# A change to a kernel

A Trainium2 kernel in raw Bass. Each change is traced through the code before it is run; then its result is given, and at the end why.

## The inputs

From the reference program:

~~~python
kernel_name = 'mk_prb_d1_jaxref_r8_989fe9'
_drawn_inputs = setup_inputs
def setup_inputs(seed: int=0):
    np.random.seed(seed)
    _w = jnp.asarray
    def _L0_attn_setup():
        import jax, jax.numpy as jnp
        import numpy as np
        H = 16
        TOPK_RATIO = 0.05
        LN_EPS = 1e-05
        def _layernorm(t, gamma, beta):
            mu = t.mean(-1, keepdims=True)
            var = t.var(-1, keepdims=True)
            return (t - mu) * jax.lax.rsqrt(var + LN_EPS) * gamma + beta
        key = jax.random.key(seed)
        ks = jax.random.split(key, 4)
        B, N, C = (2, 256, 128)
        x = jax.random.normal(ks[0], (B, N, C), dtype=jnp.float32)
        Wqkv = jax.random.normal(ks[1], (3 * C, C), dtype=jnp.float32) * (1.0 / np.sqrt(C))
        Wproj = jax.random.normal(ks[2], (C, C), dtype=jnp.float32) * (1.0 / np.sqrt(C))
        return {'x': x, 'Wqkv': Wqkv, 'bqkv': jnp.zeros((3 * C,), jnp.float32), 'q_gamma': jnp.ones((C // H,), jnp.float32), 'q_beta': jnp.zeros((C // H,), jnp.float32), 'k_gamma': jnp.ones((C // H,), jnp.float32), 'k_beta': jnp.zeros((C // H,), jnp.float32), 'alpha': jnp.full((H,), 0.5, jnp.float32), 'Wproj': Wproj, 'bproj': jnp.zeros((C,), jnp.float32)}
    _L0_attn_in = _L0_attn_setup()
    def _L0_ffn_setup():
        import jax, jax.numpy as jnp
        import numpy as np
        NUM_OPS, B, T, D = (8, 8, 64, 128)
        key = jax.random.key(seed)
        k1, k2, k3, k4 = jax.random.split(key, 4)
        x = jax.random.normal(k1, (B, T, D), dtype=jnp.float32)
        W = jax.random.normal(k2, (NUM_OPS, D, D), dtype=jnp.float32) * 0.02
        b = jnp.zeros((NUM_OPS, D), dtype=jnp.float32)
        logits = 0.001 * jax.random.normal(k3, (NUM_OPS,), dtype=jnp.float32)
        u = jax.random.uniform(k4, (NUM_OPS,), dtype=jnp.float32, minval=1e-06, maxval=1.0 - 1e-06)
        return {'x': x, 'W': W, 'b': b, 'logits': logits, 'u': u}
    _L0_ffn_in = _L0_ffn_setup()
    _d = {'L0_attn_x': _L0_attn_in['x'], 'L0_attn_Wqkv': _L0_attn_in['Wqkv'], 'L0_attn_bqkv': _L0_attn_in['bqkv'], 'L0_attn_q_gamma': _L0_attn_in['q_gamma'], 'L0_attn_q_beta': _L0_attn_in['q_beta'], 'L0_attn_k_gamma': _L0_attn_in['k_gamma'], 'L0_attn_k_beta': _L0_attn_in['k_beta'], 'L0_attn_alpha': _L0_attn_in['alpha'], 'L0_attn_Wproj': _L0_attn_in['Wproj'], 'L0_attn_bproj': _L0_attn_in['bproj'], 'L0_ffn_W': _L0_ffn_in['W'], 'L0_ffn_b': _L0_ffn_in['b'], 'L0_ffn_logits': _L0_ffn_in['logits'], 'L0_ffn_u': _L0_ffn_in['u']}
    _x0 = _d['L0_attn_x']
    _d['L0_attn_x'] = jax.random.normal(jax.random.fold_in(jax.random.key(seed), 1), (32, 256, 128), dtype=_x0.dtype)
    del _x0
    return _d
def setup_inputs(seed=0):
    import zlib
    import numpy as np
    out = dict(_drawn_inputs(seed))
    spreads = {'L0_attn_bqkv': (0.0, 0.1),
     'L0_attn_q_gamma': (1.0, 0.2),
     'L0_attn_q_beta': (0.0, 0.1),
     'L0_attn_k_gamma': (1.0, 0.2),
     'L0_attn_k_beta': (0.0, 0.8),
     'L0_attn_alpha': (0.5, 0.6),
     'L0_attn_bproj': (0.0, 0.1),
     'L0_ffn_b': (0.0, 0.1)}
    factors = {}
    for name, (base, spread) in spreads.items():
        noise = np.random.default_rng([zlib.crc32(name.encode()), seed]).standard_normal(out[name].shape)
        drawn = base * np.exp(spread * noise) if base else spread * noise
        out[name] = jnp.asarray(drawn.astype(out[name].dtype))
    for name, factor in factors.items():
        out[name] = (out[name] * factor).astype(out[name].dtype)
    return out
~~~

## The kernel

This version passes the check below. Parts that the changes do not touch are left out, as marked.

~~~python
from contextlib import ExitStack
import numpy as np
import concourse.bass as bass
from concourse import mybir
F32 = mybir.dt.float32
BF16 = mybir.dt.bfloat16
ALU = mybir.AluOpType
ACT = mybir.ActivationFunctionType
AX_X = mybir.AxisListType.X
P = 128
H = 16
D = 8
C = H * D
N = 256
NT = N // P
TOPK = max(1, int(N * 0.05))
LN_EPS = 1e-5
SUM_EPS = 1e-8
SHARE_MIN = 1e-20
Z_EPS = 1e-6
SIDE_SCALE = float(np.float32(D) ** -0.25)
UNITS = H // 2
TILES = 4
QUADS = H // 4
VW = 32
VA = D + 1
REMOVED = -1.0
HUGE = float(2 ** 40)
PARTS = 3
SLOTS = [(0, 0), (0, 1), (0, 2), (1, 0), (1, 1), (1, 2), (2, 0), (2, 1)]
SLOTS_OF = ((slice(0, 3), slice(3, 6), slice(6, 8)), (slice(0, 8, 3), slice(1, 8, 3), slice(2, 8, 3)))
ROWS = len(SLOTS) * D
POOL_TILES = (3, 3, 3, 3, 4, 3, 3, 3)
POOL_SUM = sum(POOL_TILES)
POOL_UPTO = tuple(sum(POOL_TILES[:v]) for v in range(UNITS + 1))
RING = 8
FIRST = 4
XRING = 4
STEPS = 5
GROUPS = 2 * NT * H
def wait(engine, semaphore, value):
    if isinstance(value, int) and value <= 0:
        return None
    return engine.wait_ge(semaphore, value)
def wait_alone(engine, semaphore, value, passed):
    w = wait(engine, semaphore, value)
    if w is not None:
        w.then_inc(passed, 1)
def build(nc, x, Wqkv, bqkv, q_gamma, q_beta, k_gamma, k_beta, alpha, Wproj, bproj, W, bW, logits, u, y):
    B = x.shape[0]
    OPS = W.shape[0]
    assert x.shape[1:] == (N, C) and 2 * ROWS == P
    for side in range(2):
        for p in range(PARTS):
            assert [parts[side] for parts in SLOTS[SLOTS_OF[side][p]]] == [p] * sum(parts[side] == p for parts in SLOTS)
    scratch = nc.dram_tensor("part_slots", (2, H * ROWS, N), BF16, kind="Internal").ap()
    x_t = x.rearrange("b (t p) c -> b p t c", p=P)
    y_t = y.rearrange("b (t p) c -> b p t c", p=P)
    def exists(batch):
        return not isinstance(batch, int) or 0 <= batch < B
    with ExitStack() as ctx:
        def sb(name, shape, dt=F32):
            return ctx.enter_context(nc.sbuf_tensor(name, shape, dt))
        def ps(name, shape, dt=F32):
            return ctx.enter_context(nc.psum_tensor(name, shape, dt))
        def sem(name):
            return ctx.enter_context(nc.semaphore(name))
        ident = sb("ident", [P, P])
        minus_huge = sb("minus_huge", [P, P], BF16)
        minus_one = sb("minus_one", [P, P], BF16)
        gather = sb("gather", [P, 4 * VA])
        eps_ident = sb("eps_ident", [P, P])
# ... lines 73 to 78 left out
        w_proj = sb("w_proj", [P, C])
# ... lines 80 to 85 left out
        w_sel = sb("w_sel", [P, C])
        b_sel = sb("b_sel", [PARTS, C])
        ones3 = sb("ones3", [PARTS, P], BF16)
        bias3 = sb("bias3", [PARTS, 4 * C], BF16)
# ... lines 90 to 105 left out
        xnT = sb("xnT", [P, XRING, N])
# ... lines 107 to 122 left out
        v_aug = sb("v_aug", [P, 2, NT, H, VW])
# ... lines 124 to 126 left out
        over_log = sb("over_log", [P, 3 * NT * H])
        over_rec = sb("over_rec", [P, 3 * NT * H])
        sums_sb, lin_raw = over[:, 0:NT * H], over[:, NT * H:2 * NT * H]
        k_sum = over[:, 2 * NT * H:, D]
        sums_rec, lin_rec, k_rec = (over_rec[:, i * NT * H:(i + 1) * NT * H] for i in range(3))
        lin = sb("lin", [P, 2, NT, C])
        x_res = sb("x_res", [P, NT, C])
        top = sb("top", [P, 2, TILES, 9])
        drop = sb("drop", [P, 2, TILES, 9])
        e8 = sb("e8", [P, 2, TILES, 8])
        next8 = sb("next8", [P, RING, TILES, 8])
        rest = sb("rest", [P, TILES, N])
        e = sb("e", [P, RING, TILES, N])
        gap = sb("gap", [P, 2, TILES, N], BF16)
        below = sb("below", [P, RING, TILES, N], BF16)
        kept = sb("kept", [P, 4, 2, NT, N])
        z = sb("z", [P, 2, NT, H])
        oT = sb("oT", [P, 2, QUADS // 2, 2, N])
        o_sparse = sb("o_sparse", [P, NT, C])
        osT = sb("osT", [P, N])
        out_sb = sb("out_sb", [P, NT, C])
        score_ps = ps("score_ps", [P, 2, 2, NT, N])
        turn_ps = ps("turn_ps", [P, 2, NT, N])
        pv_ps = ps("pv_ps", [P, 512])
        work_ps = ps("work_ps", [P, 512])
        names = """wqk_loaded wvp_loaded bq_loaded gb_loaded gate_loaded ops_loaded even_x_loaded odd_x_loaded res_loaded y_stored
            pool_const pool_step gather_ready ident_ready setup_p setup_q gate_step
            wqk_copied w_vpT wvp_copied wqk_ready bqk_ready gb_ready gate_diff gate_logs mix_ready wv_ready bv_ready head_ready bout_ready
            scores_ready top_ready rest_ready next_ready drop_ready e8_ready waits_passed
            exp_done gap_step below_pool below_act turn_ready turn_copied pv_ready pv_copied
            x_stats x_mean rsqrt_step rsqrt_ready newton xn_ready
            w_xT xT_copied w_qk_ready sq_ready sq_step raw_ready ss_ready
            n_step qkn_ready w_qkT w_rest part_ready slots_written first_loaded slots_loaded
            dmax_ready dsub_ready dexp_ready ksum_step ksum_ready over_logs over_ready feat_ready
            w_v_ready v_copied w_kv kv_ready w_qfT qfT_copied w_lin lin_copied lin_ready
            w_turn sums_copied eps_ready osp_ready w_osT osT_copied w_out y_ready""".split()
        s = {n: sem(n) for n in names}
        x_loaded = (s["even_x_loaded"], s["odd_x_loaded"])
        block = ctx.enter_context(nc.Block())
        def iterations(engine, body):
            for it in range(-2, B + 2):
                body(it, it % 2, it % XRING)
        @block.sync
        def _(sp):
            sp.dma_start(x_sb[:, 0], x_t[0]).then_inc(x_loaded[0], 16)
            sp.dma_start(b_row[:, :], bqkv.partition_broadcast(PARTS)).then_inc(s["bq_loaded"], 16)
            sp.dma_start(mix[:, 0, :], alpha.partition_broadcast(P)).then_inc(s["gate_loaded"], 16)
            sp.dma_start(gate[:, 0, :], logits.partition_broadcast(P)).then_inc(s["gate_loaded"], 16)
            sp.dma_start(gate[:, 1, :], u.partition_broadcast(P)).then_inc(s["gate_loaded"], 16)
            sp.dma_start(w_in[:, 2, :], Wqkv[2 * P:3 * P]).then_inc(s["wvp_loaded"], 16)
            sp.dma_start(w_in[:, 3, :], Wproj).then_inc(s["wvp_loaded"], 16)
            sp.dma_start(x_sb[:, 1], x_t[1]).then_inc(x_loaded[1], 16)
            for i, (g_in, b_in) in enumerate(((q_gamma, q_beta), (k_gamma, k_beta))):
                sp.dma_start(gamma_in[:, i, :], g_in.partition_broadcast(P)).then_inc(s["gb_loaded"], 16)
                sp.dma_start(beta_in[:, i, :], b_in.partition_broadcast(P)).then_inc(s["gb_loaded"], 16)
            sp.dma_start(w_ops[:, :, :], W.rearrange("o d e -> d o e")).then_inc(s["ops_loaded"], 16)
            sp.dma_start(b_ops[:, :, :], bW.partition_broadcast(PARTS)).then_inc(s["ops_loaded"], 16)
            sp.dma_start(b_out[:, :], bproj.partition_broadcast(PARTS)).then_inc(s["ops_loaded"], 16)
            def store(it):
                if exists(it - 2):
                    wait_alone(sp, s["y_ready"], it - 1, s["waits_passed"])
                    sp.dma_start(y_t[it - 2], out_sb[:]).then_inc(s["y_stored"], 16)
            def body(it, par, xr):
                nxt = 1 - par
                if exists(it + 3) and not (isinstance(it, int) and it < -1):
                    wait_alone(sp, s["xn_ready"], NT * (it + 2), s["waits_passed"])
                    sp.dma_start(x_sb[:, nxt], x_t[it + 3]).then_inc(x_loaded[nxt], 16)
                if exists(it - 2):
                    wait_alone(sp, s["y_ready"], it - 2, s["waits_passed"])
                    sp.dma_start(x_res[:], x_t[it - 2]).then_inc(s["res_loaded"], 16)
                if exists(it + 1):
                    wait_alone(sp, s["first_loaded"], 32 * (it + 1), s["waits_passed"])
                    wait_alone(sp, s["slots_loaded"], 32 * (it + 1), s["waits_passed"])
                    for p in range(PARTS):
                        wait_alone(sp, s["part_ready"], PARTS * (it + 1) + p + 1, s["waits_passed"])
                        for side in range(2):
                            slots = SLOTS_OF[side][p]
                            n = len(range(len(SLOTS))[slots])
                            dst = scratch[side].rearrange("(c s) n -> c s n", c=C)[:, slots]
                            sp.dma_start(dst, part[:, p, side, :].unsqueeze(1).to_broadcast([P, n, N])).then_inc(
                                s["slots_written"], 16)
                    wait_alone(sp, s["slots_written"], 16 * 2 * PARTS * (it + 2), s["waits_passed"])
                    wait_alone(sp, s["scores_ready"], UNITS * it, s["waits_passed"])
                    for units, loaded in ((slice(0, FIRST), "first_loaded"), (slice(FIRST, UNITS), "slots_loaded")):
                        for side, dst in enumerate((q_slots, k_slots)):
                            sp.dma_start(dst[:, nxt, units],
                                         scratch[side].rearrange("(g p) n -> p g n", p=P)[:, units]).then_inc(
                                             s[loaded], 16)
                store(it)
            iterations(sp, body)
            sp.wait_ge(s["y_stored"], 16 * B)
        @block.gpsimd
        def _(pool):
            def select(out, op, fill, base_, pattern, mult, n):
                pool.wait_ge(s["pool_step"], n)
                return nc.gpsimd.affine_select(out=out, in_=out, compare_op=op, fill=fill, base=base_,
                                               pattern=pattern, channel_multiplier=mult)
            nc.gpsimd.memset(ident[:], 0.0).then_inc(s["pool_step"], 1)
            select(ident[:], ALU.not_equal, 1.0, 0, [[-1, P]], 1, 1).then_inc(s["ident_ready"], 1)
            nc.gpsimd.memset(minus_huge[:], 0.0).then_inc(s["pool_step"], 1)
            nc.gpsimd.memset(own_head[:], 1.0).then_inc(s["pool_step"], 1)
            nc.gpsimd.memset(ones_row[:], 1.0).then_inc(s["pool_const"], 1)
            nc.gpsimd.memset(ones3[:], 1.0).then_inc(s["gather_ready"], 1)
            nc.gpsimd.memset(v_aug[:], 0.0).then_inc(s["pool_step"], 1)
            select(minus_huge[:], ALU.not_equal, -HUGE, 0, [[-1, P]], 1, 4).then_inc(s["pool_const"], 1)
            select(own_head[:], ALU.is_ge, 0.0, 0, [[-D, H], [0, VA]], 1, 4).then_inc(s["pool_step"], 1)
            select(own_head[:], ALU.is_ge, 0.0, D - 1, [[D, H], [0, VA]], -1, 5).then_inc(s["pool_const"], 1)
            for par in range(2):
                nc.gpsimd.memset(v_aug[:, par, :, :, D:VA], 1.0).then_inc(s["pool_const"], 1)
            nc.gpsimd.memset(top[:], 0.0).then_inc(s["pool_const"], 1)
            nc.gpsimd.memset(eps_row[:], 0.0).then_inc(s["pool_step"], 1)
            pool.wait_ge(s["pool_step"], 6)
            nc.gpsimd.memset(eps_row[:, :, D:VA], Z_EPS).then_inc(s["pool_const"], 1)
            nc.gpsimd.memset(gather[:], 0.0).then_inc(s["pool_step"], 1)
            nc.gpsimd.memset(minus_one[:], 0.0).then_inc(s["pool_step"], 1)
            used = gather[:].rearrange("p (j e) -> p j e", e=VA)
            select(used, ALU.not_equal, 1.0, 0, [[-VW, 4], [-1, VA]], 1, 7).then_inc(s["gather_ready"], 1)
            select(minus_one[:], ALU.not_equal, -1.0, 0, [[-1, P]], 1, 8).then_inc(s["gather_ready"], 1)
            pool.wait_ge(s["pool_const"], 7)
            gb = gamma[:].rearrange("p a h d -> p (a h d)")
            bb = beta[:].rearrange("p a h d -> p (a h d)")
            def halves(ap):
                return ap.rearrange("p (t f) -> p t f", t=NT)
            def heads(ap):
                return ap.rearrange("p (g d) -> p g d", d=D)
            def spread(ap):
                return ap.unsqueeze(2).to_broadcast([P, NT * 2 * H, D])
            def refine(it):
                lo = 0 if exists(it + 1) else GROUPS
                hi = GROUPS + NT if exists(it + 2) else GROUPS
                n = STEPS * (it + 2)
                v, r, half, out = (rsqrt[:, i, lo:hi] for i in range(4))
                pool.wait_ge(s["rsqrt_ready"], 2 * (it + 3))
                nc.gpsimd.tensor_tensor(half, half, v, ALU.mult).then_inc(s["newton"], 1)
                wait_alone(pool, s["newton"], n + 1, s["waits_passed"])
                nc.gpsimd.tensor_scalar(half, half, -1.0, 1.5, ALU.mult, ALU.add).then_inc(s["newton"], 1)
                pool.wait_ge(s["newton"], n + 2)
                nc.gpsimd.tensor_tensor(out, r, half, ALU.mult).then_inc(s["newton"], 1)
            def shift(it):
                n = STEPS * (it + 2)
                pool.wait_ge(s["newton"], n + 3)
                nc.gpsimd.tensor_tensor(x_shift[:, 0], moments[:, GROUPS:, 0], rsqrt[:, 3, GROUPS:],
                                        ALU.mult).then_inc(s["newton"], 1)
                wait_alone(pool, s["newton"], n + 4, s["waits_passed"])
                nc.gpsimd.tensor_scalar(x_shift[:, 1], x_shift[:, 0], -1.0, None, ALU.mult).then_inc(s["newton"], 1)
# ... lines 272 to 285 left out
            def setup(ins):
                step[0] += 1
                ins.then_inc(s["setup_q"], 1)
                pool.wait_ge(s["setup_q"], step[0])
# ... lines 290 to 318 left out
            def body(it, par, xr):
                nxt = 1 - par
                for u_ in range(UNITS):
# ... lines 322 to 377 left out
                    if u_ == 5 and exists(it + 1):
                        pool.wait_ge(s["dexp_ready"], it + 2)
                        src = qk_exp[:, nxt, :, 1, :].rearrange("p t (h d) -> p t h d", d=D)
                        for i, (dst, w) in enumerate(((k_half[:], 4), (k_quarter[:], 2),
# ... lines 382 to 384 left out
                            dst = dst.rearrange("p (t h) w -> p t h w", t=NT)
                            nc.gpsimd.tensor_tensor(dst, src[:, :, :, 0:w], src[:, :, :, w:2 * w], ALU.add).then_inc(
                                s["ksum_step" if i < 2 else "ksum_ready"], 1)
                            src = dst
                    if u_ == 7 and exists(it + 1):
                        pool.wait_ge(s["over_ready"], it + 2)
                        pool.wait_ge(s["dexp_ready"], it + 2)
                        nc.gpsimd.tensor_tensor(k_feat[:].rearrange("p t (h d) -> p t h d", d=D),
# ... lines 393 to 395 left out
                    if u_ == 7 and exists(it - 1):
                        pool.wait_ge(s["over_ready"], it + 2)
                        nc.gpsimd.tensor_tensor(o_sparse[:].rearrange("p t (h d) -> p (t h) d", d=D),
                                                sums_sb[:, :, 0:D],
                                                sums_rec.unsqueeze(2).to_broadcast([P, NT * H, D]),
                                                ALU.mult).then_inc(s["osp_ready"], 1)
            iterations(pool, body)
        @block.vector
        def _(dve):
            step = [0]
            def setup(ins):
                step[0] += 1
                ins.then_inc(s["setup_p"], 1)
                dve.wait_ge(s["setup_p"], step[0])
            def in_parts(row, cols):
                p0, p1 = bias_part[:, 0, cols], bias_part[:, 1, cols]
# ... lines 412 to 422 left out
            def newton(cols, n):
                v, r, half, out = (rsqrt[:, i, cols] for i in range(4))
                dve.wait_ge(s["rsqrt_ready"], 2 * (n // STEPS + 1))
                nc.vector.tensor_tensor(half, half, v, ALU.mult).then_inc(s["newton"], 1)
                alone(s["newton"], n + 1)
                nc.vector.tensor_scalar(half, half, -1.0, 1.5, ALU.mult, ALU.add).then_inc(s["newton"], 1)
                dve.wait_ge(s["newton"], n + 2)
                nc.vector.tensor_tensor(out, r, half, ALU.mult).then_inc(s["newton"], 1)
# ... lines 431 to 464 left out
            def stage_squares():
                dve.wait_ge(s["sq_ready"], 1)
                nc.vector.tensor_reduce(moments[:, 0:GROUPS, 1], qk_sq[:].rearrange("p (g d) -> p g d", d=D), AX_X, ALU.add).then_inc(
                    s["ss_ready"], 1)
            def stage_normalise():
                newton(slice(0, GROUPS + NT), STEPS)
                def heads(ap):
                    return ap.rearrange("p (g d) -> p g d", d=D)
                def halves(ap):
                    return ap.rearrange("p (t f) -> p t f", t=NT)
                def spread(ap):
                    return ap.unsqueeze(2).to_broadcast([P, NT * 2 * H, D])
# ... lines 477 to 504 left out
            def stage_select():
                dve.wait_ge(s["ops_loaded"], 16 * 3)
                for dst, src, n in ((w_sel, w_ops, P), (b_sel, b_ops, PARTS)):
                    setup(nc.vector.tensor_tensor(src[:], src[:], gate[0:n, 8, :].unsqueeze(2).to_broadcast([n, OPS, C]),
                                                  ALU.mult))
                    setup(nc.vector.tensor_tensor(src[:, 0:4], src[:, 0:4], src[:, 4:8], ALU.add))
                    setup(nc.vector.tensor_tensor(src[:, 0:2], src[:, 0:2], src[:, 2:4], ALU.add))
                    setup(nc.vector.tensor_tensor(dst[:], src[:, 0], src[:, 1], ALU.add))
            def stage_out_bias():
                setup(nc.vector.tensor_tensor(b_out[:], b_out[:], b_sel[:], ALU.add))
                in_parts(b_out[:], slice(3 * C, 4 * C)).then_inc(s["bout_ready"], 1)
            def alone(semaphore, value):
                wait_alone(dve, semaphore, value, s["waits_passed"])
            def body(it, par, xr):
                nxt = 1 - par
                def largest(g, q, t):
                    alone(s["scores_ready"], g + 1)
                    nc.vector.max(top[:, q, t, 1:9], score_ps[:, q, t // 2, t % 2, :]).then_inc(s["top_ready"], 1)
                def remove(u_, t):
                    g1 = it * UNITS + u_ - 1
                    wait(dve, s["next_ready"], TILES * (g1 - 1) + t + 1)
                    alone(s["e8_ready"], g1 + 1)
                    nc.vector.match_replace(rest[:, t, :], e8[:, (u_ - 1) % 2, t, :], e[:, (u_ - 1) % RING, t, :],
                                            REMOVED).then_inc(s["rest_ready"], 1)
                def following(u_, t):
                    alone(s["rest_ready"], TILES * (it * UNITS + u_ - 1) + t + 1)
                    nc.vector.max(next8[:, (u_ - 1) % RING, t, :], rest[:, t, :]).then_inc(s["next_ready"], 1)
# ... lines 532 to 586 left out
                        remove(u_, 3)
                        following(u_, 2)
                    extra(u_, 5)
                    if before:
                        following(u_, 3)
            iterations(dve, body)
        @block.scalar
        def _(act):
            act.dma_start(w_in[:, 0:2, :], Wqkv[0:2 * P].rearrange("(i p) c -> p i c", p=P)).then_inc(s["wqk_loaded"], 16)
            nc.scalar.preload_act_table_set("natural_log_exp_and_others")
            act.wait_ge(s["w_xT"], 1)
            nc.scalar.copy(w_qk[:], work_ps[:, 0:2 * C]).then_inc(s["wqk_copied"], 1)
            act.wait_ge(s["wqk_copied"], 1)
            act.sem_inc(s["xT_copied"], 1)
            def stage_gate():
                act.wait_ge(s["gate_diff"], 1)
                act.wait_ge(s["gate_loaded"], 16 * 3)
                nc.scalar.activation(gate[:, 9, :], gate[:, 3, :], ACT.Exp,
                                     accum_out=gate[:, 5, 0:1]).then_inc(s["gate_step"], 1)
                nc.scalar.activation(gate[:, 10, :], gate[:, 1, :], ACT.Ln).then_inc(s["gate_step"], 1)
                nc.scalar.activation(mix[:, 1, :], mix[:, 0, :], ACT.Exp, scale=-1.0).then_inc(s["gate_logs"], 1)
                act.wait_ge(s["gate_step"], 2)
                nc.scalar.activation(gate[:, 5, 1:2], gate[:, 5, 0:1], ACT.Ln)
                nc.scalar.activation(gate[:, 6, :], gate[:, 10, :], ACT.Ln, scale=-1.0).then_inc(s["gate_logs"], 1)
            def rsqrt_steps(it):
                lo = 0 if exists(it + 1) else GROUPS
# ... lines 613 to 629 left out
            def over_range(it):
                first = 0 if exists(it - 1) else 1 if exists(it) else 2
                last = 3 if exists(it + 1) else 2 if exists(it) else 1
                return first * NT * H, last * NT * H
            def body(it, par, xr):
                nxt = 1 - par
                for u_ in range(UNITS):
# ... lines 637 to 686 left out
                    if u_ in (0, 4) and exists(it - 1):
                        act.wait_ge(s["pv_ready"], it * QUADS + (u_ - 6) // 2 + 1)
                        if u_ == 0:
                            wait(act, s["w_turn"], it - 2)
                        nc.scalar.copy(oT[:, nxt, u_ // 4].rearrange("p a n -> p (a n)"), pv_ps[:]).then_inc(
                            s["pv_copied"], 1)
                    if u_ == 5 and exists(it - 1):
                        act.wait_ge(s["w_turn"], it)
                        wait(act, s["osp_ready"], it - 1)
                        nc.scalar.copy(sums_sb.rearrange("p g e -> p (g e)"), pv_ps[:, 0:NT * H * VA]).then_inc(
                            s["sums_copied"], 1)
                    if u_ == 0 and exists(it):
                        act.wait_ge(s["w_qfT"], it + 1)
                        wait(act, s["w_lin"], it)
                        nc.scalar.copy(qfT[:], work_ps[:, 0:N]).then_inc(s["qfT_copied"], 1)
                    if u_ in (4, 5) and exists(it + 1):
                        p = u_ - 3
                        act.wait_ge(s["w_rest"], 2 * (it + 1) + p)
                        nc.scalar.copy(part[:, p], work_ps[:].rearrange("p (a n) -> p a n", a=2)).then_inc(
                            s["part_ready"], 1)
                    if u_ == (5 if it == -1 else 4) and exists(it + 1):
                        act.wait_ge(s["dsub_ready"], it + 2)
                        nc.scalar.activation(qk_exp[:, nxt].rearrange("p t a c -> p (t a c)"), d_sub[:], ACT.Exp,
                                             scale=1.0 / SIDE_SCALE).then_inc(s["dexp_ready"], 1)
                    if u_ == 3 and exists(it - 2):
                        act.wait_ge(s["w_out"], it - 1)
                        wait(act, s["y_stored"], 16 * (it - 2))
                        nc.scalar.copy(out_sb[:], pv_ps[:, 0:NT * C].rearrange("p (t c) -> p t c", t=NT)).then_inc(
                            s["y_ready"], 1)
                    if u_ == 5 and it == -2:
                        act.wait_ge(s["newton"], STEPS)
                        act.wait_ge(s["w_xT"], 1)
                        for t in range(NT):
                            nc.scalar.activation(xn[:, t], x_sb[:, par, t], ACT.Identity, scale=rsqrt[:, 3, GROUPS + t:GROUPS + t + 1],
                                                 bias=x_shift[:, 1, t:t + 1]).then_inc(s["xn_ready"], 1)
                    if u_ == 6 and it >= -1 and (exists(it + 1) or exists(it) or exists(it - 1)):
                        if exists(it + 1):
                            act.wait_ge(s["ksum_ready"], it + 2)
                        if exists(it):
                            act.wait_ge(s["lin_copied"], it + 1)
                        if exists(it - 1):
                            act.wait_ge(s["sums_copied"], it)
                        lo, hi = over_range(it)
                        nc.scalar.activation(over_log[:, lo:hi], over[:, lo:hi, D], ACT.Ln).then_inc(
                            s["over_logs"], 1)
                    if u_ == 6 and exists(it + 2):
                        act.wait_ge(s["w_xT"], it + 4)
                        nc.scalar.copy(xnT[:, (xr + 2) % XRING], work_ps[:, 0:N]).then_inc(s["xT_copied"], 1)
                    if u_ == 7 and exists(it + 2):
                        act.wait_ge(s["w_qk_ready"], it + 3)
                        nc.scalar.activation(qk_sq[:], work_ps[:], ACT.Square,
                                             scale=float(D ** -0.5)).then_inc(s["sq_ready"], 1)
                        wait(act, s["n_step"], 2 * (it + 2))
                        nc.scalar.copy(qk_raw[:], work_ps[:]).then_inc(s["raw_ready"], 1)
                    if (it, u_) == (-2, 7):
                        act.wait_ge(s["w_vpT"], 1)
                        nc.scalar.copy(w_v[:], pv_ps[:, 0:C])
                        nc.scalar.copy(w_proj[:], pv_ps[:, C:2 * C]).then_inc(s["wvp_copied"], 1)
            iterations(act, body)
        @block.tensor
        def _(pe):
            mm = nc.tensor.matmul
            pe.wait_ge(s["wqk_loaded"], 16)
            pe.wait_ge(s["ident_ready"], 1)
            for i in range(2):
                last = nc.tensor.transpose(work_ps[:, i * P:(i + 1) * P], w_in[:, i, :], ident[:])
            last.then_inc(s["w_xT"], 1)
            def body(it, par, xr):
                nxt = 1 - par
                def scores(u_):
# ... lines 757 to 760 left out
                    if v_ == FIRST:
                        pe.wait_ge(s["slots_loaded"], 32 * (it + 1))
                    wait_alone(pe, s["exp_done"], TILES * (g1 - 1), s["waits_passed"])
                    for t in range(TILES):
                        hh, nt = t // 2, t % 2
# ... lines 766 to 818 left out
                def remainder(p):
                    pe.wait_ge(s["part_ready"], PARTS * (it + 1) + p + 1)
                    mm(work_ps[:], minus_one[:], part[:, p].rearrange("p a n -> p (a n)"), start=False,
                       stop=True, skip_group_check=True).then_inc(s["w_rest"], 1)
                def early(u_):
                    if u_ == 0 and exists(it):
# ... lines 825 to 832 left out
                    if u_ == 1 and exists(it - 2):
                        pe.wait_ge(s["osp_ready"], it - 1)
                        pe.wait_ge(s["lin_ready"], it - 1)
                        pe.wait_ge(s["pv_copied"], QUADS // 2 * it - 1 if exists(it - 1) else QUADS // 2 * B)
                        for t in range(NT):
                            dst = pv_ps[:, t * P:(t + 1) * P]
                            mm(dst, o_sparse[:, t, :], ident[:], start=True, stop=False, is_transpose=True)
                            last = mm(dst, lin[:, par, t, :], ident[:], start=False, stop=True, is_transpose=True)
                        last.then_inc(s["w_osT"], 1)
                    if u_ == 3 and exists(it - 2):
                        pe.wait_ge(s["osT_copied"], it - 1)
                        pe.wait_ge(s["bout_ready"], 1)
                        pe.wait_ge(s["res_loaded"], 16 * (it - 1))
                        for t in range(NT):
                            dst = pv_ps[:, t * C:(t + 1) * C]
                            mm(dst, ident[:], x_res[:, t, :], start=True, stop=False)
                            mm(dst, xnT[:, (xr - 2) % XRING, t * P:(t + 1) * P], w_sel[:], start=False, stop=False)
                            mm(dst, ones3[:], bias3[:, 3 * C:4 * C], start=False, stop=False)
                            last = mm(dst, osT[:, t * P:(t + 1) * P], w_proj[:], start=False, stop=True)
                        last.then_inc(s["w_out"], 1)
                    if u_ == 5 and exists(it + 1):
                        remainder(1)
# ... lines 855 to 877 left out
                def late(u_):
# ... lines 879 to 893 left out
                    if u_ == 3 and exists(it + 1):
                        wait(pe, s["lin_copied"], it + 1)
                        pe.wait_ge(s["qkn_ready"], it + 2)
                        for side in range(2):
                            for t in range(NT):
                                first = side == 0 and t == 0
                                last = mm(work_ps[:, side * N + t * P:side * N + (t + 1) * P],
                                          qkn[:, (2 * t + side) * C:(2 * t + side + 1) * C], ident[:],
                                          start=first, stop=side == 1 and t == NT - 1, is_transpose=True)
                        last.then_inc(s["w_qkT"], 1)
                    if u_ == 4 and exists(it + 1):
                        remainder(0)
                    if u_ == 6 and exists(it + 2):
                        pe.wait_ge(s["xn_ready"], NT * (it + 3))
                        wait(pe, s["v_copied"], it + 2)
                        wait(pe, s["xT_copied"], it + 3)
                        for t in range(NT):
                            last = nc.tensor.transpose(work_ps[:, t * P:(t + 1) * P], xn[:, t, :], ident[:])
                        last.then_inc(s["w_xT"], 1)
                def other_weights():
                    pe.wait_ge(s["wvp_loaded"], 16 * 2)
                    for i in range(2):
                        last = nc.tensor.transpose(pv_ps[:, i * P:(i + 1) * P], w_in[:, 2 + i, :], ident[:])
                    last.then_inc(s["w_vpT"], 1)
# ... lines 918 to 925 left out
                    if exists(it if u_ < UNITS - 1 else it + 1):
                        scores(u_)
                    late(u_)
                    if (it, u_) == (-2, 7):
                        other_weights()
            iterations(pe, body)
_NAMES = ["L0_attn_x", "L0_attn_Wqkv", "L0_attn_bqkv", "L0_attn_q_gamma", "L0_attn_q_beta", "L0_attn_k_gamma",
          "L0_attn_k_beta", "L0_attn_alpha", "L0_attn_Wproj", "L0_attn_bproj", "L0_ffn_W", "L0_ffn_b",
          "L0_ffn_logits", "L0_ffn_u"]
def kernel(**inputs):
    import concourse.bacc as bacc
    from concourse.bass_utils import run_bass_kernel_spmd
    nc = bacc.Bacc("TRN2", target_bir_lowering=False, num_devices=1)
    arrays, args = {}, []
    for name in _NAMES:
        a = np.ascontiguousarray(inputs[name])
        arrays[f"in_{name}"] = a
        args.append(nc.dram_tensor(f"in_{name}", a.shape, mybir.dt.from_np(a.dtype), kind="ExternalInput").ap())
    shape = arrays["in_L0_attn_x"].shape
    args.append(nc.dram_tensor("out_y", shape, F32, kind="ExternalOutput").ap())
# ... lines 946 to 949 left out
~~~

## The check

Each version is built for the chip and then run in the instruction-level simulator with its race detector on. The run must end, and the outputs must be finite and agree with the reference within bounds. A version can fail by a data race, a semaphore race, a deadlock, NaN or inf, wrong values, a read of memory that it has not written, or a refusal by the build. The simulator fills memory that was never written with NaN and refuses most reads of bytes that still belong to an earlier tile.

## Change 1, to the kernel above

~~~diff
--- before.py
+++ after.py
@@ -130,7 +130,7 @@
         k_sum = over[:, 2 * NT * H:, D]
         sums_rec, lin_rec, k_rec = (over_rec[:, i * NT * H:(i + 1) * NT * H] for i in range(3))
         lin = sb("lin", [P, 2, NT, C])
-        x_res = sb("x_res", [P, NT, C])
+        x_res = sb("x_res", [P, 2, NT, C])
         top = sb("top", [P, 2, TILES, 9])
         drop = sb("drop", [P, 2, TILES, 9])
         e8 = sb("e8", [P, 2, TILES, 8])
@@ -144,7 +144,7 @@
         oT = sb("oT", [P, 2, QUADS // 2, 2, N])
         o_sparse = sb("o_sparse", [P, NT, C])
         osT = sb("osT", [P, N])
-        out_sb = sb("out_sb", [P, NT, C])
+        out_sb = sb("out_sb", [P, 2, NT, C])
         score_ps = ps("score_ps", [P, 2, 2, NT, N])
         turn_ps = ps("turn_ps", [P, 2, NT, N])
         pv_ps = ps("pv_ps", [P, 512])
@@ -153,7 +153,7 @@
             pool_const pool_step gather_ready ident_ready setup_p setup_q gate_step
             wqk_copied w_vpT wvp_copied wqk_ready bqk_ready gb_ready gate_diff gate_logs mix_ready wv_ready bv_ready head_ready bout_ready
             scores_ready top_ready rest_ready next_ready drop_ready e8_ready waits_passed
-            exp_done gap_step below_pool below_act turn_ready turn_copied pv_ready pv_copied
+            exp_done gap_step below_pool below_act turn_ready turn_copied pv_ready pv_copied below_dve half_ready half_copied
             x_stats x_mean rsqrt_step rsqrt_ready newton xn_ready
             w_xT xT_copied w_qk_ready sq_ready sq_step raw_ready ss_ready
             n_step qkn_ready w_qkT w_rest part_ready slots_written first_loaded slots_loaded
@@ -164,7 +164,7 @@
         x_loaded = (s["even_x_loaded"], s["odd_x_loaded"])
         block = ctx.enter_context(nc.Block())
         def iterations(engine, body):
-            for it in range(-2, B + 2):
+            for it in range(-2, B):
                 body(it, it % 2, it % XRING)
         @block.sync
         def _(sp):
@@ -185,15 +185,12 @@
             def store(it):
                 if exists(it - 2):
                     wait_alone(sp, s["y_ready"], it - 1, s["waits_passed"])
-                    sp.dma_start(y_t[it - 2], out_sb[:]).then_inc(s["y_stored"], 16)
+                    sp.dma_start(y_t[it - 2], out_sb[:, it % 2]).then_inc(s["y_stored"], 16)
             def body(it, par, xr):
                 nxt = 1 - par
                 if exists(it + 3) and not (isinstance(it, int) and it < -1):
                     wait_alone(sp, s["xn_ready"], NT * (it + 2), s["waits_passed"])
                     sp.dma_start(x_sb[:, nxt], x_t[it + 3]).then_inc(x_loaded[nxt], 16)
-                if exists(it - 2):
-                    wait_alone(sp, s["y_ready"], it - 2, s["waits_passed"])
-                    sp.dma_start(x_res[:], x_t[it - 2]).then_inc(s["res_loaded"], 16)
                 if exists(it + 1):
                     wait_alone(sp, s["first_loaded"], 32 * (it + 1), s["waits_passed"])
                     wait_alone(sp, s["slots_loaded"], 32 * (it + 1), s["waits_passed"])
@@ -213,7 +210,11 @@
                                          scratch[side].rearrange("(g p) n -> p g n", p=P)[:, units]).then_inc(
                                              s[loaded], 16)
                 store(it)
+                if exists(it):
+                    sp.dma_start(x_res[:, par], x_t[it]).then_inc(s["res_loaded"], 16)
             iterations(sp, body)
+            store(B)
+            store(B + 1)
             sp.wait_ge(s["y_stored"], 16 * B)
         @block.gpsimd
         def _(pool):
@@ -400,6 +401,15 @@
                                                 sums_rec.unsqueeze(2).to_broadcast([P, NT * H, D]),
                                                 ALU.mult).then_inc(s["osp_ready"], 1)
             iterations(pool, body)
+            for u_ in (UNITS - 2, UNITS - 1):
+                for t in range(2):
+                    wait_alone(pool, s["next_ready"], TILES * ((B - 1) * UNITS + u_) + t + 1, s["waits_passed"])
+                    nc.gpsimd.tensor_scalar(below[:, u_, t, :], e[:, u_, t, :], next8[:, u_, t, TOPK - 9:TOPK - 8],
+                                            None, ALU.is_lt).then_inc(s["below_pool"], 1)
+            pool.wait_ge(s["over_ready"], B + 1)
+            nc.gpsimd.tensor_tensor(lin[:, (B - 1) % 2].rearrange("p t (h d) -> p (t h) d", d=D), lin_raw[:, :, 0:D],
+                                    lin_rec.unsqueeze(2).to_broadcast([P, NT * H, D]),
+                                    ALU.mult).then_inc(s["lin_ready"], 1)
         @block.vector
         def _(dve):
             step = [0]
@@ -590,6 +600,42 @@
                     if before:
                         following(u_, 3)
             iterations(dve, body)
+            def end_remove(t):
+                u_, g1 = UNITS - 1, B * UNITS - 1
+                dve.wait_ge(s["next_ready"], TILES * (g1 - 1) + t + 1)
+                alone(s["e8_ready"], g1 + 1)
+                nc.vector.match_replace(rest[:, t, :], e8[:, u_ % 2, t, :], e[:, u_, t, :],
+                                        REMOVED).then_inc(s["rest_ready"], 1)
+            def end_following(t):
+                alone(s["rest_ready"], TILES * (B * UNITS - 1) + t + 1)
+                nc.vector.max(next8[:, UNITS - 1, t, :], rest[:, t, :]).then_inc(s["next_ready"], 1)
+            end_remove(0)
+            end_remove(1)
+            end_following(0)
+            end_remove(2)
+            end_following(1)
+            end_remove(3)
+            end_following(2)
+            end_following(3)
+            for t in (2, 3):
+                alone(s["next_ready"], TILES * (B * UNITS - 1) + t + 1)
+                nc.vector.tensor_scalar(below[:, UNITS - 1, t, :], e[:, UNITS - 1, t, :],
+                                        next8[:, UNITS - 1, t, TOPK - 9:TOPK - 8], None,
+                                        ALU.is_lt).then_inc(s["below_dve"], 1)
+            for u_ in (2, 3):
+                src = (turn_ps, score_ps[:, 0])[u_ - 2]
+                dve.wait_ge(s["pv_ready"], QUADS * B - 2)
+                dve.wait_ge(s["half_ready"], u_ - 1)
+                nc.vector.tensor_scalar(kept[:, u_, 1], src[:, 1], 0.0, None, ALU.max).then_inc(s["half_copied"], 1)
+            sums = turn_ps[:, 0].rearrange("p m n -> p (m n)")[:, 0:NT * H * VA].rearrange("p (g e) -> p g e", e=VA)
+            dve.wait_ge(s["w_turn"], B)
+            dve.wait_ge(s["osp_ready"], B - 1)
+            nc.vector.reciprocal(sums_rec, sums[:, :, D]).then_inc(s["over_ready"], 1)
+            alone(s["over_ready"], B + 2)
+            dve.wait_ge(s["w_osT"], B - 1)
+            nc.vector.tensor_tensor(o_sparse[:].rearrange("p t (h d) -> p (t h) d", d=D), sums[:, :, 0:D],
+                                    sums_rec.unsqueeze(2).to_broadcast([P, NT * H, D]),
+                                    ALU.mult).then_inc(s["osp_ready"], 1)
         @block.scalar
         def _(act):
             act.dma_start(w_in[:, 0:2, :], Wqkv[0:2 * P].rearrange("(i p) c -> p i c", p=P)).then_inc(s["wqk_loaded"], 16)
@@ -710,8 +756,8 @@
                                              scale=1.0 / SIDE_SCALE).then_inc(s["dexp_ready"], 1)
                     if u_ == 3 and exists(it - 2):
                         act.wait_ge(s["w_out"], it - 1)
-                        wait(act, s["y_stored"], 16 * (it - 2))
-                        nc.scalar.copy(out_sb[:], pv_ps[:, 0:NT * C].rearrange("p (t c) -> p t c", t=NT)).then_inc(
+                        wait(act, s["y_stored"], 16 * (it - 3))
+                        nc.scalar.copy(out_sb[:, par], pv_ps[:, 0:NT * C].rearrange("p (t c) -> p t c", t=NT)).then_inc(
                             s["y_ready"], 1)
                     if u_ == 5 and it == -2:
                         act.wait_ge(s["newton"], STEPS)
@@ -743,6 +789,39 @@
                         nc.scalar.copy(w_v[:], pv_ps[:, 0:C])
                         nc.scalar.copy(w_proj[:], pv_ps[:, C:2 * C]).then_inc(s["wvp_copied"], 1)
             iterations(act, body)
+            def end_kept(u_, dst, src):
+                act.wait_ge(s["pv_ready"], B * QUADS + (u_ - 8) // 2 + 1)
+                act.wait_ge(s["turn_ready"], B * UNITS + u_ - 3)
+                nc.scalar.activation(dst, src, ACT.Relu).then_inc(s["turn_copied"], 1)
+            def end_osT(batch, src):
+                act.wait_ge(s["w_osT"], batch + 1)
+                act.wait_ge(s["w_out"], batch)
+                nc.scalar.copy(osT[:], src).then_inc(s["osT_copied"], 1)
+            def end_y(batch):
+                act.wait_ge(s["w_out"], batch + 1)
+                act.wait_ge(s["y_stored"], 16 * (batch - 1))
+                at = (batch - B + 2) * NT * C
+                nc.scalar.copy(out_sb[:, batch % 2].rearrange("p t c -> p (t c)"), work_ps[:, at:at + NT * C]).then_inc(
+                    s["y_ready"], 1)
+            side = (B - 1) % 2
+            end_kept(0, kept[:, 0], turn_ps[:])
+            act.wait_ge(s["next_ready"], TILES * (B * UNITS - 1))
+            for t in (2, 3):
+                nc.scalar.activation(below[:, UNITS - 2, t, :], e[:, UNITS - 2, t, :], ACT.Relu, scale=-1.0,
+                                     bias=next8[:, UNITS - 2, t, TOPK - 9:TOPK - 8]).then_inc(s["below_act"], 1)
+            end_kept(1, kept[:, 1], score_ps[:, 0])
+            end_kept(2, kept[:, 2, 0], turn_ps[:, 0])
+            end_osT(B - 2, score_ps[:, 1, 0].rearrange("p t n -> p (t n)")[:, 0:N])
+            act.wait_ge(s["pv_ready"], QUADS * B - 2)
+            nc.scalar.copy(oT[:, side, 0].rearrange("p a n -> p (a n)"), pv_ps[:]).then_inc(s["pv_copied"], 1)
+            end_kept(3, kept[:, 3, 0], score_ps[:, 0, 0])
+            act.wait_ge(s["pv_ready"], QUADS * B - 1)
+            nc.scalar.copy(oT[:, side, 1, 1], pv_ps[:, N:2 * N]).then_inc(s["pv_copied"], 1)
+            act.wait_ge(s["pv_ready"], QUADS * B)
+            nc.scalar.copy(oT[:, side, 1, 0], score_ps[:, 1, 1, 0, :]).then_inc(s["pv_copied"], 1)
+            end_y(B - 2)
+            end_osT(B - 1, turn_ps[:, 1].rearrange("p m n -> p (m n)")[:, 0:N])
+            end_y(B - 1)
         @block.tensor
         def _(pe):
             mm = nc.tensor.matmul
@@ -845,7 +924,7 @@
                         pe.wait_ge(s["res_loaded"], 16 * (it - 1))
                         for t in range(NT):
                             dst = pv_ps[:, t * C:(t + 1) * C]
-                            mm(dst, ident[:], x_res[:, t, :], start=True, stop=False)
+                            mm(dst, ident[:], x_res[:, par, t, :], start=True, stop=False)
                             mm(dst, xnT[:, (xr - 2) % XRING, t * P:(t + 1) * P], w_sel[:], start=False, stop=False)
                             mm(dst, ones3[:], bias3[:, 3 * C:4 * C], start=False, stop=False)
                             last = mm(dst, osT[:, t * P:(t + 1) * P], w_proj[:], start=False, stop=True)
@@ -903,6 +982,18 @@
                         last.then_inc(s["w_qkT"], 1)
                     if u_ == 4 and exists(it + 1):
                         remainder(0)
+                    if (it, u_) == (B - 1, 5):
+                        pe.wait_ge(s["lin_copied"], B)
+                        for b in (B - 2, B - 1):
+                            pe.wait_ge(s["res_loaded"], 16 * (b + 1))
+                            for t in range(NT):
+                                at = (b - B + 2) * NT * C + t * C
+                                dst = work_ps[:, at:at + C]
+                                mm(dst, ident[:], x_res[:, b % 2, t, :], start=(b == B - 2 and t == 0), stop=False,
+                                   skip_group_check=True)
+                                mm(dst, xnT[:, b % XRING, t * P:(t + 1) * P], w_sel[:], start=False, stop=False,
+                                   skip_group_check=True)
+                                mm(dst, ones3[:], bias3[:, 3 * C:4 * C], start=False, stop=False, skip_group_check=True)
                     if u_ == 6 and exists(it + 2):
                         pe.wait_ge(s["xn_ready"], NT * (it + 3))
                         wait(pe, s["v_copied"], it + 2)
@@ -929,6 +1020,95 @@
                     if (it, u_) == (-2, 7):
                         other_weights()
             iterations(pe, body)
+            side = (B - 1) % 2
+            def end_tile(r, t, dst):
+                for mc in range(NT):
+                    keys = slice(mc * P, (mc + 1) * P)
+                    out = dst[:, t // 2, mc, (t % 2) * P:(t % 2 + 1) * P]
+                    mm(out, e[:, r, t, keys], ident[:], start=True, stop=False, is_transpose=True)
+                    last = mm(out, below[:, r, t, keys], minus_huge[:], start=False, stop=True)
+                return last
+            def end_product(q, dst, heads):
+                for mc in range(NT):
+                    for j in heads:
+                        last = mm(dst[32 * j:32 * (j + 1), :], v_aug[:, side, mc, 4 * q + j, :],
+                                  kept[:, (2 * q + j // 2) % 4, j % 2, mc, :], start=(mc == 0), stop=(mc == NT - 1),
+                                  tile_position=(0, 32 * j))
+                return last
+            def end_turned(dst, rows, first):
+                for t in range(NT):
+                    last = mm(dst[:, t * P:(t + 1) * P], rows[:, t, :], ident[:], start=(first and t == 0), stop=not first,
+                              is_transpose=True, skip_group_check=True)
+                return last
+            def end_out(batch):
+                pe.wait_ge(s["osT_copied"], batch + 1)
+                for t in range(NT):
+                    at = (batch - B + 2) * NT * C + t * C
+                    last = mm(work_ps[:, at:at + C], osT[:, t * P:(t + 1) * P], w_proj[:], start=False, stop=True,
+                              skip_group_check=True)
+                last.then_inc(s["w_out"], 1)
+            pool_done = POOL_SUM * (B - 1) + POOL_UPTO[UNITS - 2]
+            act_done = TILES * (UNITS * B - 2) - pool_done
+            for u_ in range(2):
+                r = UNITS - 4 + u_
+                dst = (turn_ps, score_ps[:, 0])[u_]
+                pe.wait_ge(s["below_pool"], POOL_SUM * (B - 1) + POOL_UPTO[r + 1])
+                pe.wait_ge(s["below_act"], (UNITS * TILES - POOL_SUM) * (B - 1) + TILES * (r + 1) - POOL_UPTO[r + 1])
+                if u_ == 0:
+                    pe.wait_ge(s["turn_copied"], UNITS * B - 4)
+                else:
+                    pe.wait_ge(s["exp_done"], TILES * UNITS * B)
+                for t in range(TILES):
+                    last = end_tile(r, t, dst)
+                last.then_inc(s["turn_ready"], 1)
+                if u_ == 0:
+                    pe.wait_ge(s["sums_copied"], B - 1)
+                    end_product(1, pv_ps[:, 0:N], range(4)).then_inc(s["pv_ready"], 1)
+            old = score_ps[:, 1, 0].rearrange("p t n -> p (t n)")[:, 0:N]
+            pe.wait_ge(s["osp_ready"], B - 1)
+            end_turned(old, lin[:, B % 2], True)
+            end_turned(old, o_sparse, False).then_inc(s["w_osT"], 1)
+            for u_ in (2, 3):
+                r = UNITS - 4 + u_
+                dst = (turn_ps, score_ps[:, 0])[u_ - 2]
+                pe.wait_ge(s["turn_copied"], UNITS * B - 5 + u_)
+                pe.wait_ge(s["below_pool"], pool_done + 2 * (u_ - 1))
+                if u_ == 2:
+                    pe.wait_ge(s["below_act"], act_done + 2)
+                end_tile(r, 0, dst)
+                end_tile(r, 1, dst).then_inc(s["turn_ready"], 1)
+                if u_ == 3:
+                    pe.wait_ge(s["below_dve"], 1)
+                end_tile(r, 2, dst)
+                if u_ == 3:
+                    pe.wait_ge(s["below_dve"], 2)
+                end_tile(r, 3, dst).then_inc(s["half_ready"], 1)
+            pe.wait_ge(s["pv_copied"], QUADS // 2 * B - 1)
+            end_product(2, pv_ps[:, N:2 * N], range(4)).then_inc(s["pv_ready"], 1)
+            pe.wait_ge(s["half_copied"], 1)
+            end_product(3, score_ps[:, 1, 1, 0, :], (0, 1))
+            pe.wait_ge(s["turn_copied"], UNITS * B)
+            pe.wait_ge(s["half_copied"], 2)
+            end_product(3, score_ps[:, 1, 1, 0, :], (2, 3)).then_inc(s["pv_ready"], 1)
+            sums_ps = turn_ps[:, 0].rearrange("p m n -> p (m n)")
+            for t in range(NT):
+                over_t = sums_ps[:, t * H * VA:(t + 1) * H * VA].rearrange("p (h e) -> p h e", e=VA)[:, :, D]
+                mm(over_t, eps_ident[:], z[:, side, t, :], start=(t == 0), stop=False, skip_group_check=True)
+            for q in range(QUADS):
+                pe.wait_ge(s["pv_copied"], QUADS // 2 * B - 1 + max(q - 1, 0))
+                for t in range(NT):
+                    at = (t * QUADS + q) * 4 * VA
+                    last = mm(sums_ps[:, at:at + 4 * VA], oT[:, side, q // 2, 1 - q % 2, t * P:(t + 1) * P], gather[:],
+                              start=False, stop=(q == QUADS - 1), skip_group_check=True)
+            last.then_inc(s["w_turn"], 1)
+            end_out(B - 2)
+            new = turn_ps[:, 1].rearrange("p m n -> p (m n)")[:, 0:N]
+            pe.wait_ge(s["lin_ready"], B)
+            end_turned(new, lin[:, side], True)
+            pe.wait_ge(s["osp_ready"], B)
+            end_turned(new, o_sparse, False).then_inc(s["w_osT"], 1)
+            pe.wait_ge(s["y_ready"], B - 1)
+            end_out(B - 1)
 _NAMES = ["L0_attn_x", "L0_attn_Wqkv", "L0_attn_bqkv", "L0_attn_q_gamma", "L0_attn_q_beta", "L0_attn_k_gamma",
           "L0_attn_k_beta", "L0_attn_alpha", "L0_attn_Wproj", "L0_attn_bproj", "L0_ffn_W", "L0_ffn_b",
           "L0_ffn_logits", "L0_ffn_u"]
~~~

### Trace

1. Hunks in order.
- `x_res` and `out_sb` become `[P, 2, NT, C]`, 1 KiB more per partition each.
- Semaphores `below_dve`, `half_ready` and `half_copied` are added.
- The loop becomes `range(-2, B)`.
- SP stores from `out_sb[:, it % 2]`. The `x_res` load for `it-2` and its wait on `y_ready` go, and a load of `x_t[it]` into `x_res[:, par]` follows `store(it)`. `store(B)` and `store(B+1)` come after the loop.
- Pool tail: `below` for units 6 and 7, and the last `lin`.
- DVE tail: last `remove`/`following`, `below` tiles 2 and 3 of unit 7, half of `kept`, `sums_rec`, `o_sparse`.
- ACT: the `y_stored` wait is now `16*(it-3)`. Its tail has `below` tiles 2 and 3 of unit 6, `kept`, `osT`, `oT` and `y`.
- PE: `x_res[:, par]`, a `work_ps` preload at `(B-1, 5)`, and a tail on `turn_ps`, `score_ps`, `pv_ps` and `work_ps`.

2. Is `x_res[:, par]` overwritten too early? B is 32. At SP it=2 the load of batch 2 goes into slot 0, after `store(2)` waits `y_ready >= 1`. Batch 0's `y_ready` follows `w_out >= 1`, which follows the PE reads of slot 0. At it=31, slot 1 held batch 29, and `store(31)` waits `y_ready >= 30`. The wait in `store` closes the overwrite.

3. Can the wait on `res_loaded` be met by the wrong DMA? SP it=0 issues batch 0's load (+16) and it=1 issues batch 1's load (+16). Between the two issues, SP waits on `xn_ready`, `first_loaded`, `slots_loaded`, `part_ready`, `slots_written` and `scores_ready`. `store(1)` does nothing, because `exists(-1)` is false. None of these waits is on `res_loaded`, and none follows from batch 0's load landing. PE first waits on it at it=2, u_=3: `res_loaded >= 16*(2-1)` = 16. By then both loads can be in flight, so up to 32 increments are possible against a wait for 16.

4. Does a shared queue order them? The Trainium skill's DMA page says completion is not FIFO per issuing engine. Where two in-flight DMAs share one semaphore, it says the earlier wait can be met by the later DMA's early engine completions. So 16 can be made of parts of both loads. The removed block kept one load in flight: `y_ready >= it-2` proved that the previous load had been consumed. The passing code separates in-flight loads elsewhere, as `x_loaded = (even, odd)` does.

5. A middle trip, b=10. Load 11 is issued at it=11, after `store(11)` waits `y_ready >= 10`. That proves loads 0..9 landed, not load 10. PE at it=12 waits `res_loaded >= 176`, which is loads 0..10, while load 11 is already issued. The same ambiguity recurs. At `(31, 5)` the wait for 16*31 has load 31 possibly in flight too, while the wait for 16*32 is the full total and is sound.

6. `y_stored` has the same shape. ACT at it=4 waits `y_stored >= 16`, meaning store 0, before overwriting `out_sb[:, 0]`. Store 1 is issued at SP it=3 after `y_ready >= 2`. Batch 1's copy at ACT it=3 waits `16*0`, which `wait` skips. Stores 0 and 1 can therefore both be in flight, and either can supply counts to the wait. Formerly ACT waited for every earlier store. This is a second instance, later than step 3.

7. Does the tail deadlock? `turn_ready` leaves the loop at 8B-4. PE u_=0 needs `turn_copied >= 8B-4`, already there, and gives 8B-3, which `end_kept(0)` wants. That copy makes `turn_copied` 8B-3, which PE u_=2 wants. PE u_=3 wants 8B-2, given by `end_kept(1)`.
`half_ready` 1 and 2 come from PE, and DVE then gives `half_copied` 1 and 2. `end_product(2)` waits `pv_copied >= 2B-1`; the loop gives 2B-2 and the ACT copy adds one after `pv_ready >= 4B-2`, which `end_product(1)` gives. `end_osT(B-2)` wants `w_osT >= B-1`, issued before PE u_=2. The chain runs.

8. Does `end_product(3, ..., (0, 1))` read `kept[:, 2, 0]` too soon? PE has waited only `turn_copied >= 8B-2`, and `end_kept(2)` is the increment to 8B-1. The earlier `pv_copied >= 2B-1` comes from an ACT copy placed after `end_kept(2)`, and that queue is strict FIFO on the skill's PSUM page. `half_copied >= 1` covers the other half.

9. PSUM banks. `turn_ps` is two banks, and `score_ps` four. ACT reads `turn_ps[:, 0]` while PE writes tiles 2 and 3 into `turn_ps[:, 1]`, which is another bank. `new` in `turn_ps[:, 1]` follows `half_copied >= 1`, and DVE's reads of the sums stay in bank 0. `end_out(B-1)` writes `work_ps` after `y_ready >= B-1`, so ACT's read of columns 0 to 255 is over.

10. The `work_ps` preload: only the first matmul has `start`, which clears the bank. Columns 0 to 511 are then each overwritten once and added to. The wait `lin_copied >= B` precedes it. Its other users within that iteration are partly left out, in `early` and `late`.

11. Tail data. `lin[:, 1]` for batch 31 replaces batch 29: Pool waits `over_ready >= B+1`, whose ACT logarithm at u_=6 follows ACT's `w_out >= B-2` at u_=3, hence the PE turn. DVE's `sums_rec` write waits `osp_ready >= B-1`, closing Pool's read. `o_sparse` waits `w_osT >= B-1`. `end_y` uses `out_sb` slots 0 and 1 for batches 30 and 31, matching `store(B)` and `store(B+1)`. Operands on Pool are all SBUF.

12. The tail holds together in the printed lines. The fault met first is PE's `res_loaded >= 16` at it=2, with two unordered loads on that one semaphore; `y_stored` follows at it=4. Both hold on every schedule as missing orders, whatever the data. The remaining doubt is whether the detector credits DMAs of one queue with order, which the skill denies. A semaphore race is forecast.

Verdict before the run: it fails with a semaphore race (chance of passing: 24 in 100).

### Result

The version failed with a semaphore race.

~~~text
SemaphoreRace: PE (I-27160) waits for semaphore $108 res_loaded >= 496, which can be met by SP (I-755) (incremented it to 496) and also by SP (I-758) (incremented it to 512): on hardware the wait may pass after either.
~~~

## Trying a fix

Step 5 found this: PE at `(31, 5)` waits for 496, the total of loads 0..30, while load 31 (I-758, to 512) may overlap load 30 (I-755). SP must wait for the earlier increments before each issue. Step 6's `y_stored` needs the same, notably before batch 29's store.

~~~diff
--- before.py
+++ after.py
@@ -186,4 +186,5 @@
                 if exists(it - 2):
                     wait_alone(sp, s["y_ready"], it - 1, s["waits_passed"])
+                    wait_alone(sp, s["y_stored"], 16 * (it - 2), s["waits_passed"])
                     sp.dma_start(y_t[it - 2], out_sb[:, it % 2]).then_inc(s["y_stored"], 16)
             def body(it, par, xr):
@@ -212,4 +213,5 @@
                 store(it)
                 if exists(it):
+                    wait_alone(sp, s["res_loaded"], 16 * it, s["waits_passed"])
                     sp.dma_start(x_res[:, par], x_t[it]).then_inc(s["res_loaded"], 16)
             iterations(sp, body)
~~~

Load b is issued only after `16 * b` increments, and so is the store of batch b. Every uncounted increment then follows all those that PE or ACT counts. Both waits name DMAs already issued on SP, so they add no cycle, and both buffers stay double. The remaining risk is a separate fault in the long tail, such as `lin` of batch 30, read with no new `lin_ready` wait and likely covered by `osp_ready`, or a left-out user of `work_ps`. Chance of passing: 77 in 100.

The patched version passed the check.

The run shows `SemaphoreRace` gone with both hunks; the patched version was not run on a chip. The `res_loaded` wait cures the fault and gives up only the overlap of loads 30 and 31, since the earlier loads did not overlap. "SP must wait for the earlier increments before each issue": only load 31 lacked a separating wait. "Step 6's `y_stored` needs the same": `end_y(B - 2)` follows load 31's landing, hence batch 29's store; that hunk over-orders, untested alone. The forecast guessed at left-out lines.

## Why change 1 failed

The deciding rule is on the Trainium skill's DMA page: in-flight DMAs that share a semaphore can fill each other's count. At it=31 `exists(it + 1)` is false, so the slots block is skipped and no full DMA wait separates the last two loads.

Up to it=30 that block's `slots_written` wait separates them. The same page says that a semaphore increment lands only after every earlier write from that SDMA engine, and 128-partition copies use all 16. So load `it-1` has landed before load `it` is issued. That this explains the checker's earlier silence is likely, not printed.

A chip could be harmed: PE could read part of batch 30's `x_res[:, 0]` stale (not run). Before the change, the `y_ready >= it - 2` wait before each load protected these lines.

The trace in hindsight. The forecast was right; step 5 reached the failing pair ("16*31 has load 31 possibly in flight too"), but steps 3 and 12 put the fault at it=2.

Step 3, "none follows from batch 0's load landing": SP it=1 waits `slots_written` >= 288, met by 16-engine DMAs queued after that load, so load 1 is issued after load 0 landed. Step 4's "So 16 can be made of parts of both loads" falls by the same wait. Step 5, "The same ambiguity recurs": not for load 11, by the same wait at it=11. Step 6, "Stores 0 and 1 can therefore both be in flight": the `slots_written` wait at it=3 separates them.

At the end, PE's wait for load 31 precedes `w_out >= B - 1`, so batch 29's store has landed before `end_y(B - 2)`. The patched version's `y_stored` wait is therefore no evidence for step 6. Step 12, "The fault met first is PE's `res_loaded >= 16` at it=2": it is 496, at `(31, 5)`. Its "`y_stored` follows at it=4" and "Both hold on every schedule as missing orders" fall with steps 3 and 6.

Steps 7 and 10 rested partly on left-out lines.

To carry over. When a load is double-buffered on one semaphore, check for each wait, in the last iterations above all, that every increment it does not count is ordered after that wait or after the increments it counts, or that the waiting engine already knows it and the counted ones to have landed. A full wait between consecutive DMAs, on the earlier one or on a DMA queued after it on the same queue where both use all 16 engines, gives the second order, and a block skipped at the end may have been what supplied it.
